# Gated-delta attention: own-token scores from a Pool product, first and last chunk trimmed, bias loads and PE warm-up moved

A Trainium2 kernel in raw Bass, reviewed for correctness before it was run.

## The reference

~~~python
import numpy as np
import jax
import jax.numpy as jnp
def _softmax(x, axis=-1):
    return jax.nn.softmax(x, axis=axis)
def _gelu(x):
    return jax.nn.gelu(x, approximate=True)
def _silu(x):
    return jax.nn.silu(x)
def _sigmoid(x):
    return jax.nn.sigmoid(x)
def _layernorm(x, axis=-1, eps=1e-05):
    m = jnp.mean(x, axis=axis, keepdims=True)
    v = jnp.var(x, axis=axis, keepdims=True)
    return (x - m) / jnp.sqrt(v + eps)
def _scatter_add(tgt, idx, src, axis=0):
    return tgt.at[idx].add(src)
def _segment_sum(src, seg, n):
    return jax.ops.segment_sum(src, seg, n)
kernel_name = 'mk_seq_preln_d1_jaxref_r4_8b9ab8'
def setup_inputs(seed: int=0):
    np.random.seed(seed)
    _w = jnp.asarray
    def _L0_attn_setup():
        import jax, jax.numpy as jnp
        import numpy as np
        B, T, D = (8, 1024, 512)
        K, V = (64, 128)
        def _gated_delta(x, Wq, Wk, Wv, Wo, Wb, bb, Wd, bd):
            q = jnp.einsum('btd,dk->btk', x, Wq)
            k = jnp.einsum('btd,dk->btk', x, Wk)
            v = jnp.einsum('btd,dv->btv', x, Wv)
            beta = jax.nn.sigmoid(jnp.einsum('btd,dk->btk', x, Wb) + bb)
            delta = jax.nn.softplus(jnp.einsum('btd,dk->btk', x, Wd) + bd)
            def step(S, inp):
                qt, kt, vt, bt, dt = inp
                kv = jnp.einsum('bk,bv->bkv', kt, vt)
                S = bt[:, :, None] * S + dt[:, :, None] * kv
                ot = jnp.einsum('bk,bkv->bv', qt, S)
                return (S, ot)
            S0 = jnp.zeros((x.shape[0], Wq.shape[1], Wv.shape[1]), dtype=x.dtype)
            xs = tuple((jnp.swapaxes(a, 0, 1) for a in (q, k, v, beta, delta)))
            _, outs = jax.lax.scan(step, S0, xs)
            out = jnp.swapaxes(outs, 0, 1)
            return jnp.einsum('btv,vd->btd', out, Wo)
        key = jax.random.key(seed)
        ks = jax.random.split(key, 9)
        s_d = 1.0 / np.sqrt(D)
        s_v = 1.0 / np.sqrt(V)
        return {'x': jax.random.normal(ks[0], (B, T, D), dtype=jnp.float32), 'Wq': jax.random.uniform(ks[1], (D, K), jnp.float32, -s_d, s_d), 'Wk': jax.random.uniform(ks[2], (D, K), jnp.float32, -s_d, s_d), 'Wv': jax.random.uniform(ks[3], (D, V), jnp.float32, -s_d, s_d), 'Wo': jax.random.uniform(ks[4], (V, D), jnp.float32, -s_v, s_v), 'Wb': jax.random.uniform(ks[5], (D, K), jnp.float32, -s_d, s_d), 'bb': jax.random.uniform(ks[6], (K,), jnp.float32, -s_d, s_d), 'Wd': jax.random.uniform(ks[7], (D, K), jnp.float32, -s_d, s_d), 'bd': jax.random.uniform(ks[8], (K,), jnp.float32, -s_d, s_d)}
    _L0_attn_in = _L0_attn_setup()
    def _L0_ffn_setup():
        import jax, jax.numpy as jnp
        import numpy as np
        EPS = 1e-08
        def _quantize(w):
            gamma = jnp.mean(jnp.abs(w))
            return jnp.clip(jnp.round(w / (gamma + EPS)), -1.0, 1.0)
        def _bitlinear(x, w):
            return jnp.matmul(x, _quantize(w).T)
        key = jax.random.key(seed)
        k1, k2, k3, k4 = jax.random.split(key, 4)
        d, h = (512, 1408)
        x = jax.random.normal(k1, (4, 512, d), dtype=jnp.float32)
        w1 = jax.random.normal(k2, (h, d), dtype=jnp.float32)
        w2 = jax.random.normal(k3, (h, d), dtype=jnp.float32)
        w3 = jax.random.normal(k4, (d, h), dtype=jnp.float32)
        return {'x': x, 'w1': w1, 'w2': w2, 'w3': w3}
    _L0_ffn_in = _L0_ffn_setup()
    _d = {'L0_attn_x': _L0_attn_in['x'], 'L0_attn_Wq': _L0_attn_in['Wq'], 'L0_attn_Wk': _L0_attn_in['Wk'], 'L0_attn_Wv': _L0_attn_in['Wv'], 'L0_attn_Wo': _L0_attn_in['Wo'], 'L0_attn_Wb': _L0_attn_in['Wb'], 'L0_attn_bb': _L0_attn_in['bb'], 'L0_attn_Wd': _L0_attn_in['Wd'], 'L0_attn_bd': _L0_attn_in['bd'], 'L0_ffn_w1': _L0_ffn_in['w1'], 'L0_ffn_w2': _L0_ffn_in['w2'], 'L0_ffn_w3': _L0_ffn_in['w3']}
    _x0 = _d['L0_attn_x']
    _d['L0_attn_x'] = jax.random.normal(jax.random.fold_in(jax.random.key(seed), 1), (2, 1024, 512), dtype=_x0.dtype)
    del _x0
    return _d
def reference(L0_attn_x, L0_attn_Wq, L0_attn_Wk, L0_attn_Wv, L0_attn_Wo, L0_attn_Wb, L0_attn_bb, L0_attn_Wd, L0_attn_bd, L0_ffn_w1, L0_ffn_w2, L0_ffn_w3):
    def _L0_attn_ref(x, Wq, Wk, Wv, Wo, Wb, bb, Wd, bd):
        import jax, jax.numpy as jnp
        import numpy as np
        B, T, D = (8, 1024, 512)
        K, V = (64, 128)
        def _gated_delta(x, Wq, Wk, Wv, Wo, Wb, bb, Wd, bd):
            q = jnp.einsum('btd,dk->btk', x, Wq)
            k = jnp.einsum('btd,dk->btk', x, Wk)
            v = jnp.einsum('btd,dv->btv', x, Wv)
            beta = jax.nn.sigmoid(jnp.einsum('btd,dk->btk', x, Wb) + bb)
            delta = jax.nn.softplus(jnp.einsum('btd,dk->btk', x, Wd) + bd)
            def step(S, inp):
                qt, kt, vt, bt, dt = inp
                kv = jnp.einsum('bk,bv->bkv', kt, vt)
                S = bt[:, :, None] * S + dt[:, :, None] * kv
                ot = jnp.einsum('bk,bkv->bv', qt, S)
                return (S, ot)
            S0 = jnp.zeros((x.shape[0], Wq.shape[1], Wv.shape[1]), dtype=x.dtype)
            xs = tuple((jnp.swapaxes(a, 0, 1) for a in (q, k, v, beta, delta)))
            _, outs = jax.lax.scan(step, S0, xs)
            out = jnp.swapaxes(outs, 0, 1)
            return jnp.einsum('btv,vd->btd', out, Wo)
        return _gated_delta(x, Wq, Wk, Wv, Wo, Wb, bb, Wd, bd)
    def _L0_ffn_ref(x, w1, w2, w3):
        import jax, jax.numpy as jnp
        import numpy as np
        EPS = 1e-08
        def _quantize(w):
            gamma = jnp.mean(jnp.abs(w))
            return jnp.clip(jnp.round(w / (gamma + EPS)), -1.0, 1.0)
        def _bitlinear(x, w):
            return jnp.matmul(x, _quantize(w).T)
        x1 = _bitlinear(x, w1)
        x2 = _bitlinear(x, w2)
        hidden = jax.nn.sigmoid(x1) * x2
        return _bitlinear(hidden, w3)
    x = L0_attn_x
    x = x + _L0_attn_ref(_layernorm(x, axis=-1), L0_attn_Wq, L0_attn_Wk, L0_attn_Wv, L0_attn_Wo, L0_attn_Wb, L0_attn_bb, L0_attn_Wd, L0_attn_bd)
    x = x + _L0_ffn_ref(_layernorm(x, axis=-1), L0_ffn_w1, L0_ffn_w2, L0_ffn_w3)
    return x
_drawn_inputs = setup_inputs
def setup_inputs(seed=0):
    import zlib
    import numpy as np
    out = dict(_drawn_inputs(seed))
    spreads = {}
    factors = {'L0_attn_bb': 4.417, 'L0_attn_bd': 3.057}
    for name, (base, spread) in spreads.items():
        noise = np.random.default_rng([zlib.crc32(name.encode()), seed]).standard_normal(out[name].shape)
        drawn = base * np.exp(spread * noise) if base else spread * noise
        out[name] = jnp.asarray(drawn.astype(out[name].dtype))
    for name, factor in factors.items():
        out[name] = (out[name] * factor).astype(out[name].dtype)
    return out
~~~

## The kernel before

This version passed the check below.

Parts that the change does not touch are left out, as marked.

~~~python
import concourse.bass as bass
from concourse import mybir
from contextlib import ExitStack
class Steps:
    def __init__(self):
        self.n = 0
    def next(self):
        self.n += 1
        return self.n
def build_gated_delta_ternary_ffn(nc, x, Wq, Wk, Wv, Wo, Wb, bb, Wd, bd, w1, w2, w3, out):
    f32, f16, u32 = mybir.dt.float32, mybir.dt.float16, mybir.dt.uint32
    ALU, ACT, AX = mybir.AluOpType, mybir.ActivationFunctionType, mybir.AxisListType
    B, T, D = x.shape
    K, V, H = Wq.shape[1], Wv.shape[1], w1.shape[0]
    P = 128
    C = T // P
    DT, HT = D // P, H // P
    G = C // 2
    NL = 7
    FRONT = C
    GATED = 4
    LN_EPS, Q_EPS = 1e-5, 1e-8
    WN = HT * D
    QU = 4
    SL = WN // QU
    XS = 2048.0
    HS = 64.0
    ROUND = 1.5 * 2.0 ** 23
    QS = 3
# ... lines 30 to 35 left out
    with ctx:
        def sb(name, shape, dt=f32):
            return ctx.enter_context(nc.sbuf_tensor(name, shape, dt))
        def pb(name, dt=f32, n=512):
            return ctx.enter_context(nc.psum_tensor(name, [P, n], dt))
        def sem(name):
            return ctx.enter_context(nc.semaphore(name))
        x_sb = sb("x_sb", [P, B, C, D])
        XT = DT * 512
# ... lines 45 to 53 left out
        X = sb("X", [P, NL, 2 * P])
# ... lines 55 to 65 left out
        idle = sb("idle", [P, 4 * C])
        ident = sb("ident", [P, P])
        ident16 = ident[:, :].bitcast(f16)
        ones = sb("ones", [P, P])
        mask = sb("mask", [P, NL, P // 2])
        sc = sb("sc", [P, B, P])
        abs_part = sb("abs_part", [P, 3, QU])
        abs_sum = sb("abs_sum", [P, 3])
        gamma, inv = sb("gamma", [P, 3]), sb("inv", [P, 3])
        unround = sb("unround", [P, 1])
        q12 = sb("q12", [P, QS, 2, D], f16)
        spare = xn[:, 0, :, :].rearrange("p b d -> p (b d)").bitcast(f16).rearrange("p (s d) -> p s d", d=D)
        q3 = spare[:, 0:QS, :]
        GT = sb("GT", [P, P])
        S = sb("S", [P, V])
        oT = sb("oT", [P, B, P])
        hid = w_nat[:, 0:WN].bitcast(f16).rearrange("p (j s n) -> p s j n", s=2, j=HT)
        xT = w_nat[:, WN:WN + G * XT].bitcast(f16).rearrange("p (g s t n) -> p g s t n", g=G, s=2, t=DT)
        abs_out = [w12T[:, DT * k:DT * k + DT, 2 * P:2 * P + SL // DT] for k in range(2)]
        late = xnT[:, :, :, :, :].rearrange("p a t b n -> p (a t b n)")
        sig = late[:, 0:2 * 512].rearrange("p (s n) -> p s n", s=2)
        hid32 = late[:, 2 * 512:4 * 512].rearrange("p (s n) -> p s n", s=2)
        X_odd = w12T[:, :, H - 4 * P:H].bitcast(f32)
        class Scratch:
            def __init__(self, flat):
                self.sp = flat[:, 0:2 * P].rearrange("p (a n) -> p a n", a=2)
                self.e_b, self.e_d, self.z_abs, self.z_pos, self.z_ln, self.u_1 = (
                    flat[:, n * P:(n + 1) * P] for n in range(2, 8))
        w3T_flat = w3T[:, :, :].rearrange("p a n -> p (a n)").bitcast(f32)
        xT_last = w_nat[:, WN + (G - 1) * XT:WN + G * XT]
        scratch_front = [Scratch(w3T_flat[:, 8 * P * n:8 * P * (n + 1)]) for n in range(2)]
        scratch_late = [Scratch(xT_last[:, 8 * P * n:8 * P * (n + 1)]) for n in range(2)]
        bank = [pb(f"ffn{n}") for n in range(3)]
        lev, oc, pd = pb("lev", n=1024), pb("oc", n=1024), pb("pd")
        pab = [lev[:, b * 512:(b + 1) * 512] for b in range(B)]
        pco = [oc[:, b * 512:(b + 1) * 512] for b in range(B)]
        gt_at, upd_at = oc[:, 512 + P:512 + 2 * P], lev[:, 0:P]
        x_in = [sem(f"x_in{c}") for c in range(C)]
        w_in = [[sem(f"w{n + 1}_load{h}") for h in range(2)] for n in range(3)]
        weights_in, wv_in, wo_in = sem("weights_in"), sem("wv_in"), sem("wo_in")
        bias_in = sem("bias_in")
        consts, filled = sem("consts"), sem("filled")
        resid_ready = sem("resid_ready")
        pool_steps, dve_steps, act_steps = sem("pool_steps"), sem("dve_steps"), sem("act_steps")
        stats_ready, rstd_ready = sem("stats_ready"), sem("rstd_ready")
        xn0_ready, xn1_ready = sem("xn0_ready"), sem("xn1_ready")
        steps_done = sem("steps_done")
        tile_T = sem("tile_T")
        xnT0_ready, xnT1_ready = sem("xnT0_ready"), sem("xnT1_ready")
        proj_done, v_done, v_stored = sem("proj_done"), sem("v_done"), sem("v_stored")
        z_copied, z_ready, beta_ready, u_ready = (sem("z_copied"), sem("z_ready"), sem("beta_ready"),
                                                  sem("u_ready"))
        stored = sem("stored")
        abs_done, abs_summed, sums_spread = sem("abs_done"), sem("abs_summed"), sem("sums_spread")
        ABS = (slice(0, 2), slice(2, 3))
        ABS_ACT, ABS_ACT_DONE = (3, 4, 5, 6, 7, 8, 9), (5, 7)
        rounded12, rounded3 = sem("rounded12"), sem("rounded3")
        quantised12, quantised3 = sem("quantised12"), sem("quantised3")
        w12_in = [sem(f"w12_in{n}") for n in range(QS)]
        w3_in = [sem(f"w3_in{n}") for n in range(QS)]
        factors_ready, chain_ready, levels_done = sem("factors_ready"), sem("chain_ready"), sem("levels_done")
        scores_ready, gt_ready, o_done = sem("scores_ready"), sem("gt_ready"), sem("o_done")
        state_ready, oT_ready, attn_done = sem("state_ready"), sem("oT_ready"), sem("attn_done")
        stats2_ready, rstd2_ready, xn2_ready = sem("stats2_ready"), sem("rstd2_ready"), sem("xn2_ready")
        xhi_ready, xlo0_ready, xlo1_ready, xT_in = (sem("xhi_ready"), sem("xlo0_ready"), sem("xlo1_ready"),
                                                    sem("xT_in"))
        gate_done, up_done = sem("gate_done"), sem("up_done")
        sig_ready, hid_ready, hi_ready, lo_ready = (sem("sig_ready"), sem("hid_ready"), sem("hi_ready"),
                                                    sem("lo_ready"))
        down_done, y_ready, y_stored = sem("down_done"), sem("y_ready"), sem("y_stored")
        def kept(c, a, b):
            return store[:, c, a * P:b * P]
        def FG(c, l):
            if l == 0:
                return kept(c, 1, 3)
            return X_odd[:, l - 1, :] if c == 1 else X[:, l - 1, :]
        def F(c, l):
            return FG(c, l)[:, 0:P]
        def Gk(c, l):
            return FG(c, l)[:, P:2 * P]
        def query_beta(c):
            return store[:, c, :].rearrange("p (a n) -> p a n", n=P)[:, 0:4:3, :]
        def key_decay(c):
            return kept(c, 1, 3).rearrange("p (a n) -> p a n", a=2)
        def half(b):
            return slice(b * K, (b + 1) * K)
        def second(ap, l):
            return ap.rearrange("p (n two h) -> p n two h", two=2, h=2 ** l)[:, :, 1, :]
# ... lines 154 to 156 left out
        for l in range(NL):
            off.append(off[-1] + P // 2 ** (l + 1))
        def tot_of(c, l):
            return tot[:, c % 2, off[l - 1]:off[l]]
        def factors(c, l):
# ... lines 162 to 176 left out
        UNITS = HT + DT
        PE_AFTER = {"levels": (2, 7), "o": (4, 9), "wo": (5, 10)}
        DVE_AFTER = {"chain0": (0, 5), "chain1": (0, 5), "masks": (2, 7), "state": (4, 9),
                     "resid": (5, 11), "norm2": (5, 11), "apply": (6, 12), "xlo": (7, 12)}
        ACT_AFTER = {"gt": (2, 7), "oT": (4, 9), "xhi": (7, 12)}
        POOL_AFTER = {"fetch": (0, 3), "norm2": (6, 11), "xlo": (7, 12)}
# ... lines 183 to 187 left out
        EXPS_AT = {(0, 11): (4, 5), (0, 13): (6,), (1, 12): (7,)}
        GATES_AT = {(0, 11): (4,), (0, 12): (5,), (0, 14): (6,), (1, 13): (7,)}
# ... lines 190 to 200 left out
        def carry_wait():
            n = carried.next()
            nc.vector.memset(idle[:, n - 1:n], 0.0)
        block = ctx.enter_context(nc.Block())
        @block.sync
        def _(sp_):
            def load_x(c):
                for b in range(B):
                    sp_.dma_start(x_sb[:, b, c, :], x_v[:, b, c, :]).then_inc(x_in[c], 16)
            def load_w(n, h):
                if n < 2:
                    at = slice(0, 6) if h == 0 else slice(6, HT)
                    sp_.dma_start(nat[n].rearrange("p (j c) -> p j c", j=HT)[:, at, :], wn_v[n][:, at, :]
                                  ).then_inc(w_in[n][h], 16)
                else:
                    at = slice(2 * h, 2 * h + 2)
                    sp_.dma_start(nat[2].rearrange("p (t r) -> p t r", t=DT)[:, at, :], w3_v[:, at, :]
                                  ).then_inc(w_in[n][h], 16)
            load_x(0)
            for dst, w in ((wqk[:, :, 0:K], Wq), (wqk[:, :, K:2 * K], Wk), (wbd[:, :, 0:K], Wb),
                           (wbd[:, :, K:2 * K], Wd)):
                sp_.dma_start(dst, w.rearrange("(t p) k -> p t k", p=P)).then_inc(weights_in, 16)
            load_x(1)
            load_x(2)
            sp_.dma_start(wv[:, :, :], Wv.rearrange("(t p) k -> p t k", p=P)).then_inc(wv_in, 16)
            load_x(3)
            load_w(0, 0)
            for b in range(B):
                rows = slice(b * K, (b + 1) * K)
                sp_.dma_start(bias[rows, 0:1], bb.rearrange("(k o) -> k o", o=1)).then_inc(bias_in, 16)
                sp_.dma_start(bias[rows, 1:2], bd.rearrange("(k o) -> k o", o=1)).then_inc(bias_in, 16)
            load_w(0, 1)
            load_x(4)
            load_w(1, 0)
            load_x(5)
            load_w(1, 1)
            sp_.dma_start(wo[:, :], Wo).then_inc(wo_in, 16)
            load_w(2, 0)
            load_w(2, 1)
            load_x(6)
            load_x(7)
            def turn_x(c):
                for b in range(B):
                    sp_.wait_ge((xlo0_ready, xlo1_ready)[b], c + 1)
                    sp_.dma_start_transpose(xT_tile(c, b), xs[:, b, :, :].rearrange("p s n -> p (s n)")
                                            ).then_inc(xT_in, 16)
            def turn_w12(j):
                sp_.wait_ge(quantised12, j + 1)
                sp_.dma_start_transpose(w12T[:, :, j * P:(j + 1) * P],
                                        q12[:, j % QS, :, :].rearrange("p a n -> p (a n)")
                                        ).then_inc(w12_in[j % QS], 16)
            def turn_w3(j):
                sp_.wait_ge(quantised3, j + 1)
                if j == 0:
                    sp_.wait_ge(stored, GATED)
                sp_.dma_start_transpose(w3T[:, j, :].rearrange("p (t n) -> p t n", t=DT), q3[:, j % QS, :]
                                        ).then_inc(w3_in[j % QS], 16)
            def store_y(g, m):
                sp_.wait_ge(y_ready, 4 * g + m + 1)
                sp_.dma_start(out_v[:, m % 2, 2 * g + m // 2, :],
                              x_sb[:, m % 2, 2 * g + m // 2, :]).then_inc(y_stored, 16)
# ... lines 262 to 266 left out
            for g in range(G):
                for u in range(UNITS):
# ... lines 269 to 277 left out
                    if u >= HT:
                        store_y(g, u - HT)
            sp_.wait_ge(y_stored, 16 * 4 * G)
        @block.gpsimd
        def _(pool):
# ... lines 283 to 311 left out
            def norm(c):
                pool.wait_ge(stats_ready, c + 1)
                link(rstd(c, c, mv, rs, 1.0))
                nc.gpsimd.tensor_scalar(shift[:, c:c + 1], mv[:, c, 0, 0:1], rs[:, c, 0:1], -1.0,
                                        ALU.mult, ALU.mult).then_inc(rstd_ready, 1)
            def gates(c):
                s = scratch(c)
                pool.wait_ge(z_copied, c + 1)
                pool.wait_ge(bias_in, 64)
                nc.gpsimd.tensor_scalar(s.z_pos, kept(c, 2, 3), bias[:, 1:2], 0.0, ALU.add, ALU.max)
                pool.wait_ge(z_ready, c + 1)
                pool.wait_ge(u_ready, c + 1)
                link(nc.gpsimd.tensor_tensor(s.sp[:, 0, :], s.u_1, s.e_d, ALU.subtract))
                link(nc.gpsimd.tensor_tensor(s.sp[:, 1, :], s.z_pos, s.z_ln, ALU.add))
                link(nc.gpsimd.tensor_tensor(s.sp[:, 1, :], s.sp[:, 1, :], s.sp[:, 0, :], ALU.subtract))
                link(nc.gpsimd.tensor_tensor(kept(c, 2, 3), s.sp[:, 1, :], kept(c, 1, 2), ALU.mult))
                pool.wait_ge(beta_ready, c + 1)
                nc.gpsimd.tensor_tensor(kept(c, 1, 2), kept(c, 0, 1), kept(c, 3, 4),
                                        ALU.mult).then_inc(stored, 1)
            def fetch(c):
                pool.wait_ge(beta_ready, c + 1)
                if c > 1:
                    pool.wait_ge(state_ready, c - 1)
                for l in range(NL):
                    t = (kept(c, 3, 4) if l == 0 else tot_of(c, l)).rearrange("p (n two) -> p n two", two=2)
                    m = factors(c, l).rearrange("p (a n two) -> p a n two", a=2, two=2)
                    prod = nc.gpsimd.tensor_tensor(tot_of(c, l + 1), t[:, :, 0], t[:, :, 1], ALU.mult)
                    if l < NL - 1:
                        prod.then_inc(pool_steps, 1)
                    nc.gpsimd.tensor_copy(m[:, 0, :, 1], t[:, :, 0])
                    turn = nc.gpsimd.tensor_copy(m[:, 1, :, 0], t[:, :, 1])
                    if l < NL - 1:
                        pool.wait_ge(pool_steps, st.next())
                turn.then_inc(factors_ready, 1)
            def norm2(c):
                pool.wait_ge(stats2_ready, c + 1)
                rstd(c, C + c, mv2, rs2, XS).then_inc(rstd2_ready, 1)
            def attn(s, c):
                if s == "fetch":
                    fetch(c)
                if s == "norm2":
                    norm2(c)
                if s == "xlo":
                    xlo(c)
            def xlo(c):
                if c > 0:
                    pool.wait_ge(xT_in, 16 * B * c)
                pool.wait_ge(xhi_ready, B * c + 1)
                nc.gpsimd.tensor_tensor(xs[:, 0, 1, :], xn2[:, 0, :], xs[:, 0, 0, :],
                                        ALU.subtract).then_inc(xlo0_ready, 1)
            make_masks(range(3, NL))
            norm(0)
            make_masks(range(1, 3))
# ... lines 365 to 394 left out
                norm2(2 * g + 2)
                xlo(2 * g + 2)
                norm2(2 * g + 3)
                xlo(2 * g + 3)
                if g == 1:
                    gates(7)
        @block.scalar
        def _(act):
            st = Steps()
            def link(ins):
                ins.then_inc(act_steps, 1)
                act.wait_ge(act_steps, st.next())
            nc.scalar.preload_act_table_set("natural_log_exp_and_others")
            def evacuate_T(c):
                act.wait_ge(tile_T, 2 * c + 1)
                if c > 1:
                    act.wait_ge(v_done, c - 1)
                nc.scalar.activation(turned(c)[:, :, 0, :], tiles(t_bank(c, 0)[:, :]), ACT.Copy
                                     ).then_inc(xnT0_ready, 1)
                act.wait_ge(tile_T, 2 * c + 2)
                nc.scalar.activation(turned(c)[:, :, 1, :], tiles(t_bank(c, 1)[:, :]), ACT.Copy
                                     ).then_inc(xnT1_ready, 1)
            def vcopy(c):
                act.wait_ge(v_done, c + 1)
                nc.scalar.activation(kept(c, 4, 6), pd[:, 0:B * V], ACT.Copy).then_inc(v_stored, 1)
            def apply(c):
                act.wait_ge(rstd_ready, c + 1)
                if c > 1:
                    act.wait_ge(tile_T, 2 * c - 3)
                nc.scalar.activation(xn[:, c % 2, 0, :], tile(c, 0), ACT.Identity, scale=rs[:, c, 0:1],
                                     bias=shift[:, c:c + 1]).then_inc(xn0_ready, 1)
            def zcopy(c):
                act.wait_ge(proj_done, c + 1)
                z = z_bank(c)[:, :].rearrange("p (a b n) -> p a b n", a=2, b=B)
                for b in range(B):
                    nc.scalar.activation(query_beta(c)[half(b), :, :], z[0:K, :, b, :], ACT.Copy)
                    copied = nc.scalar.activation(key_decay(c)[half(b), :, :], z[K:2 * K, :, b, :], ACT.Copy)
                copied.then_inc(z_copied, 1)
            def exps(c):
# ... lines 434 to 439 left out
                link(nc.scalar.activation(s.e_d, s.z_abs, ACT.Exp, scale=-1.0))
                nc.scalar.activation(s.z_ln, s.e_d, ACT.Ln, bias=ones[:, 0:1]).then_inc(z_ready, 1)
            def absum(i):
                n, q = i // QU, i % QU
# ... lines 444 to 449 left out
            def sign12(j):
# ... lines 451 to 453 left out
                for n in range(2):
                    done = nc.scalar.activation(q12[:, j % QS, n, :], nat[n][:, j * D:(j + 1) * D], ACT.Sign,
                                                bias=unround[:, 0:1])
                done.then_inc(quantised12, 1)
            def sign3(j):
                act.wait_ge(rounded3, DT if j < 5 else 2 * DT)
                if j >= QS:
                    act.wait_ge(w3_in[j % QS], 16 * (j // QS))
                nc.scalar.activation(tiles(q3[:, j % QS, :]),
                                     nat[2].rearrange("p (t r) -> p t r", t=DT)[:, :, j * P:(j + 1) * P], ACT.Sign,
                                     bias=unround[:, 0:1]).then_inc(quantised3, 1)
            def attn(s, c):
                if s == "gt":
                    act.wait_ge(levels_done, c + 1)
                    nc.scalar.activation(GT[:, :], gt_at, ACT.Copy).then_inc(gt_ready, 1)
                if s == "oT":
                    act.wait_ge(o_done, c + 1)
                    if c > 0:
                        act.wait_ge(attn_done, c)
                    nc.scalar.activation(oT[:, :, :], oc[:, :].rearrange("p (b n) -> p b n", b=B)[:, :, 0:P],
                                         ACT.Copy).then_inc(oT_ready, 1)
                if s == "xhi":
                    if c > 0:
                        act.wait_ge(xT_in, 16 * B * c)
                    for b in range(B):
# ... lines 479 to 485 left out
            evacuate_T(1)
            act.wait_ge(bias_in, 64)
            link(nc.scalar.activation(bias[:, 0:1], bias[:, 0:1], ACT.Copy, scale=-1.0))
            exps(0)
            vcopy(0)
# ... lines 491 to 564 left out
        def _(dve):
# ... lines 566 to 569 left out
            def statistics(c, stats, mv, out_sem):
# ... lines 571 to 575 left out
                for b in range(B):
                    done = nc.vector.bn_aggr(mv[:, c, b, :], stats[:, c, b, :])
                done.then_inc(out_sem, 1)
            def mean_var(c):
                dve.wait_ge(x_in[c], 32)
                statistics(c, stats, mv, stats_ready)
            def apply(c):
# ... lines 583 to 585 left out
                nc.vector.tensor_scalar(xn[:, c % 2, 1, :], tile(c, 1), mv[:, c, 1, 0:1], rs[:, c, 1:2],
                                        ALU.subtract, ALU.mult).then_inc(xn1_ready, 1)
            def gates(c):
                s = scratch(c)
                dve.wait_ge(z_ready, c + 1)
                nc.vector.tensor_scalar(s.u_1, s.e_d, 1.0, -1.0, ALU.add, ALU.add).then_inc(u_ready, 1)
                link(nc.vector.tensor_scalar(s.e_b, s.e_b, 1.0, None, ALU.add))
                nc.vector.reciprocal(kept(c, 3, 4), s.e_b).then_inc(beta_ready, 1)
            def absum(i):
                n, q = i // QU, i % QU
# ... lines 596 to 598 left out
            def sum_up(which):
                dve.wait_ge(abs_done, ABS_ACT_DONE[which])
                nc.vector.tensor_reduce(abs_sum[:, ABS[which]], abs_part[:, ABS[which], :], AX.X,
                                        ALU.add).then_inc(abs_summed, 1)
            def steps(which):
                dve.wait_ge(sums_spread, which + 1)
                link(nc.vector.tensor_scalar(gamma[:, ABS[which]], sums_at(which), 1.0 / (H * D), Q_EPS,
                                             ALU.mult, ALU.add))
                nc.vector.reciprocal(inv[:, ABS[which]], gamma[:, ABS[which]]).then_inc(steps_done, 1)
                dve.wait_ge(steps_done, which + 1)
            def round12(j):
                for n in range(2):
                    at = nat[n][:, j * D:(j + 1) * D]
                    done = nc.vector.tensor_scalar(at, at, inv[:, n:n + 1], ROUND, ALU.mult, ALU.add)
                done.then_inc(rounded12, 1)
            def round3(k):
                t, h = k % DT, k // DT
                at = nat[2][:, t * H + R3_CUT[h]:t * H + R3_CUT[h + 1]]
                nc.vector.tensor_scalar(at, at, inv[:, 2:3], ROUND, ALU.mult, ALU.add).then_inc(rounded3, 1)
            def chain(c, levels):
                for l in levels:
                    n, h = P // 2 ** (l + 1), 2 ** l
                    step = nc.vector.tensor_tensor(
                        FG(c, l + 1).rearrange("p (n h) -> p n h", h=h),
                        FG(c, l).rearrange("p (n h) -> p n h", h=h),
                        factors(c, l).unsqueeze(2).broadcast_to([P, 4 * n, h]), ALU.mult)
                    if l < NL - 1:
                        link(step)
                    else:
                        step.then_inc(chain_ready, 1)
            def attn(s, c):
# ... lines 630 to 635 left out
                if s == "chain1":
                    chain(c, range(4, NL))
                if s == "masks":
                    dve.wait_ge(levels_done, c + 1)
                    if c > 0:
                        dve.wait_ge(o_done, c)
                    scores = lev[:, :].rearrange("p (b n) -> p b n", b=B)
                    for l in range(NL):
                        n, h = P // 2 ** (l + 1), 2 ** l
                        link(nc.vector.copy_predicated(
                            sc[:, :, :].rearrange("p b (n two h) -> p b n two h", two=2, h=h)[:, :, :, 1, :],
                            level(mask[:, l, :], l).unsqueeze(1).broadcast_to([P, B, n, h]).bitcast(u32),
                            scores[:, :, l * K:(l + 1) * K].rearrange("p b (n h) -> p b n h", h=h)))
                    dve.wait_ge(gt_ready, c + 1)
                    nc.vector.copy_predicated(
                        sc[:, :, :], ident[:, :].unsqueeze(1).broadcast_to([P, B, P]).bitcast(u32),
                        oc[:, :].rearrange("p (b n) -> p b n", b=B)[:, :, 0:P]).then_inc(scores_ready, 1)
                if s == "state":
                    dve.wait_ge(o_done, c + 1)
                    for b in range(B):
                        done = nc.vector.scalar_tensor_tensor(
                            S[half(b), :], S[half(b), :], tot_of(c, NL)[half(b), :], upd_at[half(b), :],
                            ALU.mult, ALU.add)
                    done.then_inc(state_ready, 1)
                if s == "resid":
                    dve.wait_ge(attn_done, c + 1)
                    for b in range(B):
                        done = nc.vector.tensor_tensor(tile(c, b), tile(c, b), wo_bank(c, b)[:, :], ALU.add)
                    done.then_inc(resid_ready, 1)
                if s == "norm2":
                    dve.wait_ge(resid_ready, c + 1)
                    statistics(c, stats2, mv2, stats2_ready)
                if s == "apply":
                    dve.wait_ge(rstd2_ready, c + 1)
                    if c > 0:
                        dve.wait_ge(xhi_ready, B * c)
                        dve.wait_ge(xlo0_ready, c)
                        dve.wait_ge(xlo1_ready, c)
                    for b in range(B):
                        nc.vector.tensor_scalar(xn2[:, b, :], tile(c, b), mv2[:, c, b, 0:1], rs2[:, c, b:b + 1],
                                                ALU.subtract, ALU.mult).then_inc(xn2_ready, 1)
                if s == "xlo":
                    if c > 0:
                        dve.wait_ge(xT_in, 16 * B * c)
                    dve.wait_ge(xhi_ready, B * c + 2)
                    nc.vector.tensor_tensor(xs[:, 1, 1, :], xn2[:, 1, :], xs[:, 1, 0, :],
                                            ALU.subtract).then_inc(xlo1_ready, 1)
            nc.vector.memset(unround[:, :], -ROUND)
            nc.vector.memset(S[:, :], 0.0)
            nc.vector.memset(sc[:, :, :], 0.0)
            nc.vector.memset(tmk[:, :, :], 1.0)
            nc.vector.memset(ones[:, :], 1.0).then_inc(filled, 1)
            mean_var(0)
            apply(0)
            mean_var(1)
            mean_var(2)
            apply(1)
            mean_var(3)
            apply(2)
            gates(0)
            absum(0)
# ... lines 697 to 706 left out
            attn("chain1", 1)
            attn("state", 0)
            gates(2)
            mean_var(5)
# ... lines 711 to 738 left out
            def group(g):
                for u in range(UNITS):
                    if u < HT:
# ... lines 742 to 746 left out
                        nc.vector.scalar_tensor_tensor(hid32[:, u % 2, :], bank[(2 * u + 1) % 3][:, :],
                                                       HS / XS, sig[:, u % 2, :], ALU.mult,
                                                       ALU.mult).then_inc(hid_ready, 1)
                    if 1 <= u <= HT:
                        dve.wait_ge(hi_ready, g * HT + u)
# ... lines 752 to 756 left out
                    if u >= HT:
# ... lines 758 to 760 left out
                        nc.vector.scalar_tensor_tensor(y, bank[(2 * HT + m) % 3][:, :], 1.0 / HS, y, ALU.mult,
                                                       ALU.add).then_inc(y_ready, 1)
                    for c in GATES_AT.get((g, u), ()):
                        gates(c)
# ... lines 765 to 777 left out
        def _(pe):
            pe.wait_ge(consts, 1)
            def transposes(c, b):
# ... lines 781 to 783 left out
                for t in range(DT):
                    done = nc.tensor.transpose(t_bank(c, b)[:, t * P:(t + 1) * P], xn[:, c % 2, b, t * P:(t + 1) * P],
                                               ident[:, :])
                done.then_inc(tile_T, 1)
            def project_z(c):
                pe.wait_ge(xnT0_ready, c + 1)
# ... lines 790 to 792 left out
                for a, w in enumerate((wqk, wbd)):
                    for t in range(DT):
                        done = nc.tensor.matmul(z_bank(c)[:, a * 256:(a + 1) * 256], w[:, t, :],
                                                turned(c)[:, t, :, :], start=t == 0, stop=t == DT - 1)
                done.then_inc(proj_done, 1)
            def project_v(c):
                if c > 0:
                    pe.wait_ge(v_stored, c)
                for b in range(B):
                    for t in range(DT):
                        done = nc.tensor.matmul(pd[:, b * V:(b + 1) * V], turned(c)[:, t, b, :], wv[:, t, :],
                                                start=t == 0, stop=t == DT - 1)
                done.then_inc(v_done, 1)
            def spread(which):
                pe.wait_ge(abs_summed, which + 1)
                pe.wait_ge((resid_ready, v_stored)[which], (2, FRONT)[which])
                nc.tensor.matmul(sums_at(which), ones[:, :], abs_sum[:, ABS[which]], start=True, stop=True
                                 ).then_inc(sums_spread, 1)
            def attn(s, c):
                if s == "levels":
                    pe.wait_ge(chain_ready, c + 1)
                    if c > 0:
                        pe.wait_ge(state_ready, c)
                        pe.wait_ge(oT_ready, c)
                        if c > 1:
                            pe.wait_ge(resid_ready, c)
                    for l in range(NL):
                        for b in range(B):
                            nc.tensor.matmul(pab[b][:, l * K:(l + 1) * K], Gk(c, l)[half(b), :],
                                             second(F(c, l)[half(b), :], l), start=True, stop=True)
                    for b in range(B):
                        nc.tensor.matmul(pco[b][:, 0:P], Gk(c, 0)[half(b), :], kept(c, 0, 1)[half(b), :],
                                         start=True, stop=True)
                    nc.tensor.transpose(gt_at, Gk(c, NL), ident[:, :]).then_inc(levels_done, 1)
                if s == "o":
                    pe.wait_ge(scores_ready, c + 1)
                    pe.wait_ge(gt_ready, c + 1)
                    if c > 0:
                        pe.wait_ge(state_ready, c)
                    for b in range(B):
                        nc.tensor.matmul(pco[b][:, 0:P], S[half(b), :], F(c, NL)[half(b), :],
                                         start=True, stop=False)
                    for b in range(B):
                        nc.tensor.matmul(pco[b][:, 0:P], kept(c, 4 + b, 5 + b), sc[:, b, :],
                                         start=False, stop=True)
                    for b in range(B):
                        done = nc.tensor.matmul(upd_at[half(b), :], GT[:, half(b)], kept(c, 4 + b, 5 + b),
                                                start=True, stop=True)
                    done.then_inc(o_done, 1)
                if s == "wo":
                    pe.wait_ge(oT_ready, c + 1)
                    if c > 0:
                        pe.wait_ge(state_ready, c + 1)
                    else:
                        pe.wait_ge(xnT0_ready, 5)
                        pe.wait_ge(xnT1_ready, 5)
                    for b in range(B):
                        done = nc.tensor.matmul(wo_bank(c, b)[:, :], oT[:, b, :], wo[:, :], start=True, stop=True)
                    done.then_inc(attn_done, 1)
            def turn(c):
                for b in range(B):
                    transposes(c, b)
            def keep_warm(count):
                for _ in range(count):
                    nc.tensor.matmul(lev[:, 512:512 + 2 * P], ident16[:, 0:P], ident16[:, 0:2 * P], start=True, stop=True)
            keep_warm(54)
            turn(0)
            pe.wait_ge(weights_in, 16 * 4)
            project_z(0)
            turn(1)
            pe.wait_ge(wv_in, 16)
            project_v(0)
            project_z(1)
            turn(2)
            project_v(1)
            project_z(2)
            turn(3)
            project_v(2)
            attn("levels", 0)
            project_z(3)
# ... lines 873 to 893 left out
            def bank_free(g, n):
# ... lines 895 to 899 left out
                if m < 2 * HT:
                    pe.wait_ge(hid_ready if m % 2 else sig_ready, g * HT + m // 2 + 1)
                else:
                    pe.wait_ge(y_ready, g * DT + m - 2 * HT + 1)
            def group(g):
                pe.wait_ge(xT_in, 64 * g + 64)
                for u in range(UNITS):
                    if u < HT:
                        if g == 0:
                            pe.wait_ge(w12_in[u % QS], 16 * (u // QS + 1))
                        for a in range(2):
# ... lines 911 to 914 left out
                            for t in range(DT):
                                for part in range(2):
                                    done = nc.tensor.matmul(
                                        bank[n % 3][:, :], w12T[:, a * DT + t, u * P:(u + 1) * P],
                                        xT[:, g, part, t, :],
                                        start=t == 0 and part == 0, stop=t == DT - 1 and part == 1)
                            done.then_inc((gate_done, up_done)[a], 1)
                    else:
                        m = u - HT
                        bank_free(g, 2 * HT + m)
                        for part in range(2):
                            for j in range(HT):
# ... lines 927 to 930 left out
                                done = nc.tensor.matmul(bank[(2 * HT + m) % 3][:, :],
                                                        hid[:, part, j, m * P:(m + 1) * P], w3T[:, j, :],
                                                        start=part == 0 and j == 0,
                                                        stop=part == 1 and j == HT - 1)
                        done.then_inc(down_done, 1)
                    if g < G - 1:
                        for s, k in stages(PE_AFTER, u):
# ... lines 938 to 942 left out
_INS = ['L0_attn_x', 'L0_attn_Wq', 'L0_attn_Wk', 'L0_attn_Wv', 'L0_attn_Wo', 'L0_attn_Wb', 'L0_attn_bb',
        'L0_attn_Wd', 'L0_attn_bd', 'L0_ffn_w1', 'L0_ffn_w2', 'L0_ffn_w3']
def kernel(**inputs):
# ... lines 946 to 952 left out
    for name in _INS:
        a = _np.ascontiguousarray(inputs[name])
        arrays[f"in_{name}_dram"] = a
        args.append(nc.dram_tensor(f"in_{name}_dram", a.shape, _mybir.dt.from_np(a.dtype),
                                   kind="ExternalInput").ap())
    x = inputs['L0_attn_x']
    out = nc.dram_tensor("out_0_dram", x.shape, _mybir.dt.float32, kind="ExternalOutput").ap()
# ... lines 960 to 963 left out
~~~

## The change

Only the diagonal of the query-by-key product was ever used, so the two 128x128 matmuls per chunk are replaced by an elementwise product on Pool and one two-column matmul against a batch indicator. The first chunk no longer multiplies by a zero state, and the last chunk no longer computes a state that nobody reads. The bias loads move to the scalar queue so that they arrive earlier. A few warm-up matmuls move behind the first transposes to keep the PE clock up while it waits for weights.

~~~diff
--- before.py
+++ after.py
@@ -76,8 +76,10 @@
         q12 = sb("q12", [P, QS, 2, D], f16)
         spare = xn[:, 0, :, :].rearrange("p b d -> p (b d)").bitcast(f16).rearrange("p (s d) -> p s d", d=D)
         q3 = spare[:, 0:QS, :]
         GT = sb("GT", [P, P])
+        own = sb("own", [P, 2, P])
+        batch = sb("batch", [P, B])
         S = sb("S", [P, V])
         oT = sb("oT", [P, B, P])
         hid = w_nat[:, 0:WN].bitcast(f16).rearrange("p (j s n) -> p s j n", s=2, j=HT)
         xT = w_nat[:, WN:WN + G * XT].bitcast(f16).rearrange("p (g s t n) -> p g s t n", g=G, s=2, t=DT)
@@ -98,8 +100,9 @@
         bank = [pb(f"ffn{n}") for n in range(3)]
         lev, oc, pd = pb("lev", n=1024), pb("oc", n=1024), pb("pd")
         pab = [lev[:, b * 512:(b + 1) * 512] for b in range(B)]
         pco = [oc[:, b * 512:(b + 1) * 512] for b in range(B)]
+        own_at = oc[:, 2 * P:2 * P + B]
         gt_at, upd_at = oc[:, 512 + P:512 + 2 * P], lev[:, 0:P]
         x_in = [sem(f"x_in{c}") for c in range(C)]
         w_in = [[sem(f"w{n + 1}_load{h}") for h in range(2)] for n in range(3)]
         weights_in, wv_in, wo_in = sem("weights_in"), sem("wv_in"), sem("wo_in")
@@ -122,8 +125,9 @@
         rounded12, rounded3 = sem("rounded12"), sem("rounded3")
         quantised12, quantised3 = sem("quantised12"), sem("quantised3")
         w12_in = [sem(f"w12_in{n}") for n in range(QS)]
         w3_in = [sem(f"w3_in{n}") for n in range(QS)]
+        own_ready = sem("own_ready")
         factors_ready, chain_ready, levels_done = sem("factors_ready"), sem("chain_ready"), sem("levels_done")
         scores_ready, gt_ready, o_done = sem("scores_ready"), sem("gt_ready"), sem("o_done")
         state_ready, oT_ready, attn_done = sem("state_ready"), sem("oT_ready"), sem("attn_done")
         stats2_ready, rstd2_ready, xn2_ready = sem("stats2_ready"), sem("rstd2_ready"), sem("xn2_ready")
@@ -224,12 +228,8 @@
             load_x(2)
             sp_.dma_start(wv[:, :, :], Wv.rearrange("(t p) k -> p t k", p=P)).then_inc(wv_in, 16)
             load_x(3)
             load_w(0, 0)
-            for b in range(B):
-                rows = slice(b * K, (b + 1) * K)
-                sp_.dma_start(bias[rows, 0:1], bb.rearrange("(k o) -> k o", o=1)).then_inc(bias_in, 16)
-                sp_.dma_start(bias[rows, 1:2], bd.rearrange("(k o) -> k o", o=1)).then_inc(bias_in, 16)
             load_w(0, 1)
             load_x(4)
             load_w(1, 0)
             load_x(5)
@@ -342,8 +342,9 @@
                     turn = nc.gpsimd.tensor_copy(m[:, 1, :, 0], t[:, :, 1])
                     if l < NL - 1:
                         pool.wait_ge(pool_steps, st.next())
                 turn.then_inc(factors_ready, 1)
+                nc.gpsimd.tensor_tensor(own[:, c % 2, :], kept(c, 0, 1), Gk(c, 0), ALU.mult).then_inc(own_ready, 1)
             def norm2(c):
                 pool.wait_ge(stats2_ready, c + 1)
                 rstd(c, C + c, mv2, rs2, XS).then_inc(rstd2_ready, 1)
             def attn(s, c):
@@ -403,8 +404,11 @@
             st = Steps()
             def link(ins):
                 ins.then_inc(act_steps, 1)
                 act.wait_ge(act_steps, st.next())
+            for b in range(B):
+                nc.scalar.dma_start(bias[half(b), 0:1], bb.rearrange("(k o) -> k o", o=1)).then_inc(bias_in, 16)
+                nc.scalar.dma_start(bias[half(b), 1:2], bd.rearrange("(k o) -> k o", o=1)).then_inc(bias_in, 16)
             nc.scalar.preload_act_table_set("natural_log_exp_and_others")
             def evacuate_T(c):
                 act.wait_ge(tile_T, 2 * c + 1)
                 if c > 1:
@@ -462,9 +466,9 @@
                 nc.scalar.activation(tiles(q3[:, j % QS, :]),
                                      nat[2].rearrange("p (t r) -> p t r", t=DT)[:, :, j * P:(j + 1) * P], ACT.Sign,
                                      bias=unround[:, 0:1]).then_inc(quantised3, 1)
             def attn(s, c):
-                if s == "gt":
+                if s == "gt" and c < C - 1:
                     act.wait_ge(levels_done, c + 1)
                     nc.scalar.activation(GT[:, :], gt_at, ACT.Copy).then_inc(gt_ready, 1)
                 if s == "oT":
                     act.wait_ge(o_done, c + 1)
@@ -645,18 +649,22 @@
                         link(nc.vector.copy_predicated(
                             sc[:, :, :].rearrange("p b (n two h) -> p b n two h", two=2, h=h)[:, :, :, 1, :],
                             level(mask[:, l, :], l).unsqueeze(1).broadcast_to([P, B, n, h]).bitcast(u32),
                             scores[:, :, l * K:(l + 1) * K].rearrange("p b (n h) -> p b n h", h=h)))
-                    dve.wait_ge(gt_ready, c + 1)
+                    if c < C - 1:
+                        dve.wait_ge(gt_ready, c + 1)
                     nc.vector.copy_predicated(
                         sc[:, :, :], ident[:, :].unsqueeze(1).broadcast_to([P, B, P]).bitcast(u32),
-                        oc[:, :].rearrange("p (b n) -> p b n", b=B)[:, :, 0:P]).then_inc(scores_ready, 1)
-                if s == "state":
+                        own_at.unsqueeze(2).broadcast_to([P, B, P])).then_inc(scores_ready, 1)
+                if s == "state" and c < C - 1:
                     dve.wait_ge(o_done, c + 1)
                     for b in range(B):
-                        done = nc.vector.scalar_tensor_tensor(
-                            S[half(b), :], S[half(b), :], tot_of(c, NL)[half(b), :], upd_at[half(b), :],
-                            ALU.mult, ALU.add)
+                        if c == 0:
+                            done = nc.vector.tensor_copy(S[half(b), :], upd_at[half(b), :])
+                        else:
+                            done = nc.vector.scalar_tensor_tensor(
+                                S[half(b), :], S[half(b), :], tot_of(c, NL)[half(b), :], upd_at[half(b), :],
+                                ALU.mult, ALU.add)
                     done.then_inc(state_ready, 1)
                 if s == "resid":
                     dve.wait_ge(attn_done, c + 1)
                     for b in range(B):
@@ -680,9 +688,11 @@
                     dve.wait_ge(xhi_ready, B * c + 2)
                     nc.vector.tensor_tensor(xs[:, 1, 1, :], xn2[:, 1, :], xs[:, 1, 0, :],
                                             ALU.subtract).then_inc(xlo1_ready, 1)
             nc.vector.memset(unround[:, :], -ROUND)
-            nc.vector.memset(S[:, :], 0.0)
+            for b in range(B):
+                nc.vector.memset(batch[half(b), b:b + 1], 1.0)
+                nc.vector.memset(batch[half(1 - b), b:b + 1], 0.0)
             nc.vector.memset(sc[:, :, :], 0.0)
             nc.vector.memset(tmk[:, :, :], 1.0)
             nc.vector.memset(ones[:, :], 1.0).then_inc(filled, 1)
             mean_var(0)
@@ -819,31 +829,33 @@
                     for l in range(NL):
                         for b in range(B):
                             nc.tensor.matmul(pab[b][:, l * K:(l + 1) * K], Gk(c, l)[half(b), :],
                                              second(F(c, l)[half(b), :], l), start=True, stop=True)
-                    for b in range(B):
-                        nc.tensor.matmul(pco[b][:, 0:P], Gk(c, 0)[half(b), :], kept(c, 0, 1)[half(b), :],
-                                         start=True, stop=True)
-                    nc.tensor.transpose(gt_at, Gk(c, NL), ident[:, :]).then_inc(levels_done, 1)
+                    pe.wait_ge(own_ready, c + 1)
+                    done = nc.tensor.matmul(own_at, own[:, c % 2, :], batch[:, :], start=True, stop=True)
+                    if c < C - 1:
+                        done = nc.tensor.transpose(gt_at, Gk(c, NL), ident[:, :])
+                    done.then_inc(levels_done, 1)
                 if s == "o":
                     pe.wait_ge(scores_ready, c + 1)
-                    pe.wait_ge(gt_ready, c + 1)
                     if c > 0:
                         pe.wait_ge(state_ready, c)
+                        for b in range(B):
+                            nc.tensor.matmul(pco[b][:, 0:P], S[half(b), :], F(c, NL)[half(b), :],
+                                             start=True, stop=False)
                     for b in range(B):
-                        nc.tensor.matmul(pco[b][:, 0:P], S[half(b), :], F(c, NL)[half(b), :],
-                                         start=True, stop=False)
-                    for b in range(B):
-                        nc.tensor.matmul(pco[b][:, 0:P], kept(c, 4 + b, 5 + b), sc[:, b, :],
-                                         start=False, stop=True)
-                    for b in range(B):
-                        done = nc.tensor.matmul(upd_at[half(b), :], GT[:, half(b)], kept(c, 4 + b, 5 + b),
-                                                start=True, stop=True)
+                        done = nc.tensor.matmul(pco[b][:, 0:P], kept(c, 4 + b, 5 + b), sc[:, b, :],
+                                                start=c == 0, stop=True)
+                    if c < C - 1:
+                        pe.wait_ge(gt_ready, c + 1)
+                        for b in range(B):
+                            done = nc.tensor.matmul(upd_at[half(b), :], GT[:, half(b)], kept(c, 4 + b, 5 + b),
+                                                    start=True, stop=True)
                     done.then_inc(o_done, 1)
                 if s == "wo":
                     pe.wait_ge(oT_ready, c + 1)
                     if c > 0:
-                        pe.wait_ge(state_ready, c + 1)
+                        pe.wait_ge(state_ready, min(c + 1, C - 1))
                     else:
                         pe.wait_ge(xnT0_ready, 5)
                         pe.wait_ge(xnT1_ready, 5)
                     for b in range(B):
@@ -854,10 +866,11 @@
                     transposes(c, b)
             def keep_warm(count):
                 for _ in range(count):
                     nc.tensor.matmul(lev[:, 512:512 + 2 * P], ident16[:, 0:P], ident16[:, 0:2 * P], start=True, stop=True)
-            keep_warm(54)
+            keep_warm(48)
             turn(0)
+            keep_warm(4)
             pe.wait_ge(weights_in, 16 * 4)
             project_z(0)
             turn(1)
             pe.wait_ge(wv_in, 16)
~~~

## The check

The check is the build for the chip, then a run in the instruction-level simulator with its race detector on. The run must end, and the outputs must be finite and agree with the reference within bounds. The ways it can end:

A. it passes
B. a data race: two accesses to the same memory (SBUF, PSUM or DRAM) that nothing orders, a PSUM bank conflict among them
C. a semaphore race: a wait that different increments can meet, or an increment or clear that is not ordered with a wait and can change what the wait sees
D. deadlock or hang: instructions wait on each other for ever, whether the build finds the cycle, the simulator stops, or the run times out
E. NaN or inf turns up in an output or on the way
F. wrong values: finite, but they differ from the reference by more than the check allows
G. a read of memory that was never written or still holds another tile's data, or an access out of bounds
H. the build refuses the kernel: no space, an operand or instruction that the hardware rules do not allow, or a check of the builder such as low-precision accumulation
I. the chip stops the program with an error

## The review, before the run

**Own-token score, the maths.** `own` is `kept(c, 0, 1) * Gk(c, 0)`, that is q·(delta·k) with (batch, k) on partitions and time free. The matmul contracts all 128 partitions against `batch`, giving `own_at[t, b]` in [128, 2]. `own_at.unsqueeze(2).broadcast_to([P, B, P])` under the `ident` mask puts that on the diagonal of `sc[t, b, t']`. This equals the old diagonal. `batch` is fully written: column b is 1.0 on `half(b)` and 0.0 on `half(1 - b)`.

**`own` buffer.**
- Pool writes it in `fetch(c)`; PE waits `own_ready, c + 1`. There is one increment per fetch, eight in all.
- Slot `c % 2` is reused by `fetch(c + 2)`, which waits `state_ready, c + 1`. State(c) waits for `o_done, c + 1`, which follows levels(c) on PE, so the old read is over.
- Its input `kept(c, 2, 3)` is written by Pool's `gates(c)` under `link`, so it is complete if `gates(c)` precedes `fetch(c)` on Pool. That order is in lines not shown. Previously `fetch` needed only beta, so this is a new dependency. `gates(7)` at the end of g == 1 is consistent with it.

**`own_at` in PSUM.**
- It is `oc[:, 256:258]`, bank 0 of `oc`, clear of `pco[0][:, 0:P]`. `start=True` clears the bank's bits while no group is open there.
- Before it, levels(c) waits `oT_ready, c`, so ACT has finished reading `oc`.
- After it, DVE's read precedes `scores_ready`, and PE writes `pco` only after that.

**Moved `gt_ready` wait.** PE now writes `pco[1]`, the bank that holds `gt_at`, without waiting for `gt_ready` directly. DVE still waits `gt_ready, c + 1` before the copy that posts `scores_ready`, so ACT's read is ordered through DVE. The direct wait remains before `GT` is read. For c = 7 there is no transpose, ACT copy or wait.

**First chunk.**
- `start=c == 0` makes the score matmul open its own group, one bank per b.
- `S` loses its memset; its first write is `tensor_copy` from `upd_at` on both halves. Its first read is o(1) after `state_ready, 1`. Nothing reads it unwritten.

**Last chunk, counts.**
- `state_ready` reaches 7. The waits are `c - 1` in fetch (at most 6), `c` in levels and o (at most 7), and `min(c + 1, C - 1)` in wo (at most 7).
- `gt_ready` reaches 7, and both visible waits are guarded by `c < C - 1`.
- `levels_done` and `o_done` still rise eight times, because `done` is rebound on every path.
- wo(7) does not need state(7): `upd_at` is not written in that trip, and `oT_ready, 8` already follows the DVE reads of `lev`.

**Bias loads.** Four DMAs of 16 still meet `bias_in, 64`, with the same access patterns. Scalar DMAs are legal, and `half` is defined before the block.

**`batch` ordering.** The memsets come early on DVE; PE first reads `batch` behind `chain_ready, 1`, a much later DVE increment. The old `S` memset relied on the same pattern.

**Warm-up.** `keep_warm(4)` now writes `lev[:, 512:768]` after `turn(0)`, while ACT may be reading `t_bank(0, b)`. If `t_bank(0, 1)` were in that bank, chunk 0 would be corrupted or race.
- The `t_bank` body is not shown.
- levels(0) overwrites `lev` and `oc` before `project_z(3)` has waited for chunk 3's evacuation, so `t_bank(3, ·)` lies outside both.
- The wait at 5 in wo(0), for chunk 4's evacuation, with no `resid_ready` wait in levels(1), suggests that chunk 4's transposes use the ffn banks.
- Chunk 0 most likely does the same, but that is inference.

**Space.** `own` adds 1 KiB per partition and `batch` 8 bytes. The many aliases (`X_odd`, `q3`, `Scratch`) show that SBUF is tight against its limit. A rough sum of the visible tensors comes near that limit, so a refusal is possible. PSUM does not grow and one more semaphore fits.

**Operand rules.** A two-column fp32 matmul has a precedent in `spread`, and a zero-step operand has one in `factors(...)`. Pool touches SBUF only.

The place that deserves the least trust is the second `keep_warm`, followed by the SBUF total.

Chances: A 0.73, B 0.06, C 0.01, D 0.03, E 0.01, F 0.06, G 0.02, H 0.07, I 0.01.

Forecast: A

## The result

The version passed the check. It also gave the right result on a Trainium2 chip.

## Which parts matter

Each of these was run through the same check:

- the change without its part at lines 346 to 407 (from `def norm2(c):`) of the kernel before: deadlocked ("DeadlockException: Deadlock detected! / simulate(): machine quiescent with 11 timeline(s) still parked — deadlock: /   core 0 I-1428: parked on SemWait { wait: SyncWait { sync_type: semaphore, id: 136, ant_name: Some("z_ready"), wait_mode: sem_ge_imm, wait_value: Some(1), wait_reg: None }, receive_overhead_ns: 7 }")
- the change without its part at lines 684 to 840 (from `nc.vector.memset(S[:, :], 0.0)`) of the kernel before: read memory that it had not written, or went out of bounds ("RuntimeError: Attempt to read data for psum tensor oc (id: 5) accessed memory that's uninitialized")

## Why

**Own-token score: who writes, who reads.** Pool forms `own[:, c % 2, :]` at the end of `fetch(c)` and posts `own_ready`. PE waits `pe.wait_ge(own_ready, c + 1)` before `nc.tensor.matmul(own_at, own[:, c % 2, :], batch[:, :], start=True, stop=True)`. DVE reads `own_at` in "masks" after `dve.wait_ge(levels_done, c + 1)`, and that increment hangs on the same matmul (c = 7) or on the transpose after it in PE order (c < 7).

The values hold because only the diagonal of the old product survived the `ident` mask. The new matmul sums q·(delta·k) over each batch's 64 partitions, since column b of `batch` is 1.0 on `half(b)` and 0.0 on the other half.

One run shows that the halves of this edit need each other. Without the part from `nc.vector.memset(S[:, :], 0.0)` up to the score and state matmuls, DVE already read `own_at` while PE still wrote the old `pco[b][:, 0:P]`. The run stopped with "accessed memory that's uninitialized" on `oc`. Among the PE writes whose place is printed, none but the new matmul reaches columns 256 and 257 of `oc`.

**Reuse of `own`.** `fetch(c + 2)` waits for `state_ready` at c + 1. State(c) waits for `o_done`, which follows levels(c) on PE, so the slot's reader has finished. A single slot, with the rest unchanged, would have lost this margin (not run).

**The wait for `gt_ready` that moved.** PE now writes `pco[1]`, the bank that holds `gt_at`, without its own wait for ACT's copy. DVE still executes `dve.wait_ge(gt_ready, c + 1)` before the operation that posts `scores_ready`, and PE waits for that. Dropping the DVE wait too would have left ACT's read and PE's write of one bank unordered (not run).

**First chunk.** `start=c == 0` lets the score matmul open the group, now that the product with `S` is skipped. `S` has no memset, but `tensor_copy` fills both halves before `state_ready` reaches 1, and o(1) waits for 1.

**Last chunk.** `state_ready` and `gt_ready` now end at 7. The visible waits ask for at most 7, because of `min(c + 1, C - 1)` in "wo" and the `c < C - 1` guards. A plain `c + 1` in "wo" would have asked for 8 and hung (not run). `done` is bound on every path, so `levels_done` and `o_done` still rise eight times.

**Bias loads.** Four DMAs of 16 on the scalar queue meet the waits for 64. The other run shows that they carry the program. Without the part that holds them and Pool's `own` product, it deadlocked with a wait for `z_ready` at 1. In ACT's order, `act.wait_ge(bias_in, 64)` stands before `exps(0)`, which posts `z_ready`. Pool's `gates` waits for `bias_in` before `z_ready`, so of the printed waiters only DVE in `gates(0)` can be parked there. DVE waits for ACT, and ACT for loads that no queue issues. That run removed the `own` product too, so it does not test `own_ready` alone.

**Second `keep_warm`.** It writes `lev[:, 512:768]` after `turn(0)`. The whole version passed with the race detector on, so no unordered access was found there. The body of `t_bank` is not printed, so which line secures it is not settled. Nor does any run show whether these matmuls help the speed.

## On a chip

The simulator pass alone leaves open how overlaps fall at real engine speeds; the Trainium skill's PSUM page says that the hardware does not arbitrate a bank collision, so the order through DVE to `scores_ready` matters there. The result on a Trainium2 chip was right, but nothing shown says how many runs that covers.

## The review in hindsight

The forecast was right. The deciding steps were the counts, "`state_ready` reaches 7" set against each visible wait, and the finding that the removed PE wait survives as "DVE still waits `gt_ready, c + 1` before the copy that posts `scores_ready`". The pairing of `own_at`'s writer with its reader also bears weight, as the run without the new PE matmul and the `batch` fills confirms.

The real weakness is the space argument. "A rough sum of the visible tensors comes near that limit" gives no sum, and many tensors lie in lines left out, so the 0.07 on H rested on no stated total. The build accepted the extra tensors.

The doubt over the second `keep_warm` was fairly marked as inference, since the body of `t_bank` is not printed. The review did not spell out that the moved bias loads stand ahead of ACT's first wait for them, which is what keeps that wait satisfiable.

## What to carry to other kernels

When a producer and its consumer change place together, check that every new read has a writer ordered before it: here, leaving out the new PE matmul and the `batch` fills gave a read of uninitialised PSUM. When loads move to another queue, find the waits for them and confirm that the full count is still issued; leaving that part out here ended in a deadlock reported on a later semaphore. Since the PSUM page says that different engines must be kept apart by bank and quadrant, follow a removed wait through the other engines to see whether its order still arrives.
